# A change to a kernel

A Trainium2 kernel in raw Bass. Each change is traced through the code before it is run; then its result is given, and at the end why.

## The inputs

From the reference program:

~~~python
kernel_name = 'mk_cond_seq_d2_seqx_r2_06de17'
~~~

The reference program's inputs, by name, type and shape:

~~~text
x: float32 [8, 512, 512]
cond_2048: float32 [8, 1024]
mask_BxSx1_fk1: float32 [8, 512, 1]
L0_cond_ln_w: float32 [512]
L0_cond_ln_b: float32 [512]
L0_cond_Wq: float32 [512, 512]
L0_cond_bq: float32 [512]
L0_cond_Wk: float32 [512, 512]
L0_cond_bk: float32 [512]
L0_cond_Wv: float32 [512, 512]
L0_cond_bv: float32 [512]
L0_cond_W_emb: float32 [1024, 1024]
L0_cond_b_emb: float32 [1024]
L0_cond_ln2_w: float32 [512]
L0_cond_ln2_b: float32 [512]
L0_cond_W_out: float32 [512, 512]
L0_cond_b_out: float32 [512]
L1_cond_ln_g: float32 [512]
L1_cond_ln_b: float32 [512]
L1_cond_ada_w: float32 [1536, 1024]
L1_cond_ada_b: float32 [1536]
L1_cond_in_proj_w: float32 [2048, 512]
L1_cond_conv_w: float32 [1024, 4]
L1_cond_conv_b: float32 [1024]
L1_cond_x_proj_w: float32 [96, 1024]
L1_cond_dt_proj_w: float32 [1024, 64]
L1_cond_dt_proj_b: float32 [1024]
L1_cond_A_log: float32 [1024, 16]
L1_cond_D_param: float32 [1024]
L1_cond_out_proj_w: float32 [512, 1024]
~~~

## The kernel

This version passes the check below. Parts that the changes do not touch are left out, as marked.

~~~python
from contextlib import ExitStack
import concourse.bass as bass
from concourse import mybir
F32 = mybir.dt.float32
ALU = mybir.AluOpType
ACT = mybir.ActivationFunctionType
AX = mybir.AxisListType
P = 128
EPS = 1e-5
MASK_BIAS = 1e6
def build(nc, d):
    B, T, D = d["x"].shape
    TT, DT = T // P, D // P
    H = 8
    DH = D // H
    PAIRS = H // 2
    KC = d["cond"].shape[1]
    DI = d["w_out2"].shape[0]
    CT = DI // P
    N = 16
    R = 64
    XP = R + 2 * N
    NU = 2
    UN = N // NU
    NG = 4
    GN = N // NG
    WR = 4
    UB = CT * UN
# ... lines 29 to 35 left out
    NCOL = at
    assert NCOL == d["cols"].shape[1]
    ctx = ExitStack()
    with ctx:
        def sb(name, n):
            return ctx.enter_context(nc.sbuf_tensor(name, [P, n], F32))
        def sem(name):
            return ctx.enter_context(nc.semaphore(name))
# ... lines 44 to 81 left out
        TD = TT * D
        ARENA = 37888
        arena = sb("arena", ARENA)
        def views(*sizes):
            out, o = [], 0
            for n in sizes:
                out.append(arena[:, o:o + n])
                o += n
            assert o <= ARENA, o
            return out
# ... lines 92 to 111 left out
        work = a_work.rearrange("p (w n t) -> p w n t", w=WR, n=NU)
        xmT = [tiled(a, DT) for a in (a_xmT0, a_xmT1)]
        res, sz, dt = (tiled(a, 2) for a in (a_res, a_sz, a_dt))
        bankA = ctx.enter_context(nc.psum_tensor("bankA", [P, 4, 512], F32))
        bankB = ctx.enter_context(nc.psum_tensor("bankB", [P, 4, 512], F32))
        dA = bankA[:, :, :].rearrange("p (s n) t -> p s n t", s=2)
        dtu, ybank = bankB[:, 0, :], bankB[:, 1, :]
        gbank = [bankB[:, 2, :], bankB[:, 3, :]]
        S = {n: sem(n) for n in (
            "cols_in", "cond_in", "bc_in", "gate_b_in", "wk_in", "wq_in", "wv_in", "wo_in", "wemb_in", "wada_in", "w2_in",
            "ident_made", "sync_passed", "pre_step", "cond_act", "emb_mm", "ada_mm", "emb_col", "ada_col", "gate_row", "gate_stored", "nega",
            "x_in", "xr_in", "mask_in", "ln_step", "xn_done", "xnT_mm", "xnT_sb", "kT_mm", "kb_done", "kmax_done", "k_exp",
            "yT_mm", "sT_done", "cur0_set", "curm_set", "q_mm", "q_biased", "q_max", "q_shift", "q_exp", "q_sum", "q_rec", "wo_mm", "xr_biased",
            "x1_done", "x1_stored", "ln3_step", "ln_norm", "ln2_norm", "ln3_norm", "half_made", "xh_done", "xhT_mm", "xhT_sb", "xh_stored", "v_mm", "v_done", "mbv_done", "maskb_done", "ekt_mm", "ek_sb", "k_rec", "eqT_mm", "eqT_sb",
            "att_mm", "att_sb", "y_mm", "y_sb", "ln2_step", "yn_done",
            "dA_zeroed", "a_ready", "bx_done", "scanned", "hc_done", "reduced", "y_raw", "y_done", "dtu_done", "sp_step", "dt_done",
            "sz_done", "filled0", "filled1", "freed0", "freed1", "conv_a", "conv_tap", "u_done", "xm_in", "gbc_in",
            "xmT_done", "cur1_set", "xd_done", "bcd_stored", "o_scaled", "res_added")}
        res_in, out_stored = [sem("res_in0"), sem("res_in1")], [sem("out_stored0"), sem("out_stored1")]
        b_in, c_in = [sem(f"b_in{g}") for g in range(NG)], [sem(f"c_in{g}") for g in range(NG)]
        filled, freed = [S["filled0"], S["filled1"]], [S["freed0"], S["freed1"]]
        STEPS = [["D1", "O0", "Z1", "O1a"], ["O1b", "D2", "O2", "Z2"], ["D3", "O3", "I0", "Z3"],
                 ["D4", "I1", "I2", "I3", "Z4"], ["D5", "I4", "I5", "Z5"], ["D6", "I6", "I7", "Z6"],
                 ["D7", "P", "Z7"], ["D8", "Z8"]]
        PRODUCTS = {"D": 1, "Z": DT, "O": CT, "I": DT, "P": CT}
        def has(name, first, last):
            return not (first and name[0] == "O") and not (last and (name[0] in "IP" or name[1:] == str(CT)))
        def batch_jobs(first, last):
            return [n.rstrip("a") for step in STEPS for n in step if n[-1] != "b" and has(n.rstrip("ab"), first, last)]
        def spread(c, first, last):
            seq = []
            for n in STEPS[c]:
                name, kt = n.rstrip("ab"), PRODUCTS[n[0]]
                ks = range(kt // 2) if n[-1] == "a" else range(kt // 2, kt) if n[-1] == "b" else range(kt)
                if has(name, first, last):
                    seq += [(name, k) for k in ks]
            return [[x for n, x in enumerate(seq) if n * UN // len(seq) == k] for k in range(UN)]
        def ended(c, k, late, kinds, first, last):
            out = []
            for e, part in enumerate(spread(c, first, last)):
                out += [n for n, q in part if q == PRODUCTS[n[0]] - 1 and n[0] in kinds and min(e + late, UN - 1) == k]
            return out
        JOBS_A_BATCH = len(batch_jobs(False, False))
        number, n = {}, 0
        pre = [f"I{j}" for j in range(CT)] + ["P", "D0", "Z0"]
        for copy, jobs in (("pre", pre), ("first", batch_jobs(True, False)), ("odd", batch_jobs(False, False)),
                           ("even", batch_jobs(False, False))):
            for j in jobs:
                number[copy, j] = n
                n += 1
        n += (B // 2 - 2) * 2 * JOBS_A_BATCH
        for copy, jobs in (("last", batch_jobs(False, True)), ("post", ["O0", "O1", "O2", "O3"])):
            for j in jobs:
                number[copy, j] = n
                n += 1
        def job(copy, it, name, off=0):
            n = number[copy, name] + off
            k = n // 2
            return n % 2, (it * JOBS_A_BATCH + k if copy in ("odd", "even") else k)
        COPIES_LOOP = [("odd", 1), ("even", 2)]
        def l0_iterations(eng, body):
            body(0, False, True, True)
            body(1, True, True, True)
            with eng.Fori(2, B - 1) as i:
                body(i, True, True, True)
            body(B - 1, True, True, False)
            body(B, True, False, False)
        def l1_iterations(eng, body):
            body("first", 0, 0, 0, True, False)
            with eng.Fori(0, B // 2 - 1) as it:
                for copy, off in COPIES_LOOP:
                    body(copy, it, it * 2 + off, off % 2, False, False)
            body("last", 0, B - 1, (B - 1) % 2, False, True)
        def started(b):
            return not (isinstance(b, int) and b == 0)
        BY_LAST_USE = (1, 2, 3, 0)
        def second(b):
            return isinstance(b, int) and b == 1
        block = ctx.enter_context(nc.Block())
        @block.sync
        def _(sp_):
# ... lines 193 to 203 left out
            def second_weights():
                sp_.wait_ge(S["gate_row"], 1)
                sp_.dma_start(d["gate_d"], gate_sb[0:B, :]).then_inc(S["gate_stored"], 16)
                sp_.dma_start(w_in, d["w_in"].rearrange("(k p) n -> p k n", p=P)).then_inc(S["w2_in"], 16)
                sp_.dma_start(w_out2, d["w_out2"].rearrange("(k p) n -> p k n", p=P)).then_inc(S["w2_in"], 16)
                sp_.dma_start(w_xp, d["w_xp"].rearrange("(k p) n -> p k n", p=P)).then_inc(S["w2_in"], 16)
                sp_.dma_start(w_dt, d["w_dt"]).then_inc(S["w2_in"], 16)
            def l0(i, prev, cur_, nxt):
# ... lines 212 to 216 left out
                if prev:
                    if second(i):
                        sp_.wait_ge(S["emb_mm"], 1)
                    else:
                        sp_.wait_ge(S["x1_stored"], 16 * (i - 1))
                        sp_.sem_inc(S["sync_passed"], 1)
                        sp_.wait_ge(S["xh_done"], TT * (i - 1))
                        sp_.sem_inc(S["sync_passed"], 1)
                    sp_.dma_start(xr, d["x"][bass.ds(i - 1, 1), :, :].rearrange("a (t p) n -> p (a t) n", p=P)).then_inc(S["xr_in"], 16)
                if cur_ and not nxt:
                    sp_.wait_ge(S["v_mm"], TT * B)
                    sp_.wait_ge(S["xh_stored"], 16)
# ... lines 229 to 242 left out
            def load_xm(b, par):
                sp_.dma_start(xmT[par], d["xh"][bass.ds(b, 1), :, :].rearrange("a (m p) t -> p (a m) t", p=P)).then_inc(S["xm_in"], 16)
            def load_bc(b):
# ... lines 246 to 250 left out
                for g in range(NG):
                    rows = d["bc_d"].rearrange("n t -> (n t)").rearrange("(a m) -> a m", a=1)
                    if started(b):
                        sp_.wait_ge(S["bx_done"], UB * b - UN + 2 * (g + 1))
                        sp_.sem_inc(S["sync_passed"], 1)
                    sp_.dma_start(a_bb[:, g * GN * T:(g + 1) * GN * T], rows[:, g * GN * T:(g + 1) * GN * T].to_broadcast([P, GN * T])).then_inc(b_in[g], 16)
                    if started(b):
                        sp_.wait_ge(S["hc_done"], UB * b - UN + 2 * (g + 1))
                        sp_.sem_inc(S["sync_passed"], 1)
                    sp_.dma_start(a_cb[:, g * GN * T:(g + 1) * GN * T], rows[:, (N + g * GN) * T:(N + (g + 1) * GN) * T].to_broadcast([P, GN * T])).then_inc(c_in[g], 16)
# ... lines 261 to 280 left out
            load_bc(0)
            def l1(copy, it, b, par, first, last):
                if not last:
                    if not first:
                        sp_.wait_ge(S["reduced"], UB * b)
                        sp_.sem_inc(S["sync_passed"], 1)
                    load_xm(b + 1, 1 - par)
                if not first:
                    outputs(b - 1)
                if not last:
                    load_bc(b + 1)
            l1_iterations(sp_, l1)
# ... lines 293 to 296 left out
        def _(pe):
            def transposes(out, blocks):
                for k, blk in enumerate(blocks):
                    mm = pe.transpose(out[:, k * P:(k + 1) * P], blk, ident[:, :])
                return mm
            def product(out, lhs, rhs, kt):
                for k in range(kt):
                    mm = pe.matmul(out, lhs(k), rhs(k), start=(k == 0), stop=(k == kt - 1))
                return mm
            def conditions():
                pe.wait_ge(S["cond_act"], 1)
                pe.wait_ge(S["wemb_in"], 16)
                pe.wait_ge(S["xnT_sb"], DT)
                cv = cond[:, :].rearrange("p (k b) -> p k b", k=KC)
                for m in range(2 * DT):
                    mm = product(bankA[:, 1, m * B:(m + 1) * B], lambda k: w_emb[:, k, m * P:(m + 1) * P], lambda k: cv[:, k, :], KC)
                mm.then_inc(S["emb_mm"], 1)
                pe.wait_ge(S["wada_in"], 16)
                for m in range(2 * DT):
                    product(bankA[:, 2, m * B:(m + 1) * B], lambda k: w_ada[:, k, m * P:(m + 1) * P], lambda k: cv[:, k, :], KC)
                product(bankA[0:B, 3, :], lambda k: cv[:, k, :], lambda k: w_ada[:, k, 2 * D:3 * D], KC).then_inc(S["ada_mm"], 1)
            def next_norm(i):
                pe.wait_ge(S["xh_done"], TT * i)
                for m in BY_LAST_USE:
                    if m == 0 and not (isinstance(i, int) and i == B):
                        pe.wait_ge(S["att_sb"], 2 * (i + 1))
                    transposes(bankA[:, m, :], [xh[:, t, m * P:(m + 1) * P] for t in range(TT)]).then_inc(S["xhT_mm"], 1)
# ... lines 324 to 396 left out
            def conditions_after(pe):
                conditions()
                pe.wait_ge(S["emb_col"], 1)
                pe.wait_ge(S["ada_col"], 1)
                pe.wait_ge(S["gate_row"], 1)
            def run(copy, it, b, par, name, ks):
                bank, before = job(copy, it, name)
                out = gbank[bank]
                kind, j = name[0], int(name[1:] or 0)
                nb, npar = (0, 0) if copy == "pre" else (b + 1, 1 - par)
                if ks[0] == 0:
                    if number[copy, name] >= 2:
                        pe.wait_ge(freed[bank], before)
                    if kind == "I" and j == 0:
                        pe.wait_ge(S["xmT_done"], DT * (nb + 1))
                    elif kind == "P":
                        pe.wait_ge(S["u_done"], CT * (nb + 1))
                    elif kind == "D" and j in (0, CT):
                        pe.wait_ge(S["xd_done"], nb + 1)
                    elif kind == "O" and j == 0:
                        pe.wait_ge(S["y_done"], CT * (b + 1 if copy == "post" else b))
                for k in ks:
                    ends = dict(start=(k == 0), stop=(k == PRODUCTS[kind] - 1))
                    if kind == "I":
                        mm = pe.matmul(out, w_in[:, k, j * P:(j + 1) * P], xmT[npar][:, k, :], **ends)
                    elif kind == "P":
                        mm = pe.matmul(out[0:XP, :], w_xp[:, k, :], uy[npar][:, k, :], **ends)
                    elif kind == "D":
                        c = j % CT
                        mm = pe.matmul(out, w_dt[:, c * P:(c + 1) * P], xd[0:R, :], **ends)
                    elif kind == "Z":
                        c = j % CT
                        zp = npar if copy == "pre" or j == CT else par
                        mm = pe.matmul(out, w_in[:, k, DI + c * P:DI + (c + 1) * P], xmT[zp][:, k, :], **ends)
                    else:
                        opar = par if copy == "post" else 1 - par
                        mm = pe.matmul(out, uy[opar][:, k, j * P:(j + 1) * P], w_out2[:, k, :], **ends)
                if ks[-1] == PRODUCTS[kind] - 1:
                    mm.then_inc(filled[bank], 1)
            def whole(copy, b, par, names):
                for name in names:
                    run(copy, 0, b, par, name, range(PRODUCTS[name[0]]))
            def l1(copy, it, b, par, first, last):
                for c in range(CT):
                    parts = spread(c, first, last)
                    for k in range(UN):
                        u = UB * b + c * UN + k
                        pe.wait_ge(S["hc_done"], u + 1)
                        if k == 0 and not (first and c == 0):
                            pe.wait_ge(S["y_raw"], CT * b + c)
                        for n in range(NU):
                            mm = pe.matmul(ybank, ident[:, :], work[:, (c * UN + k) % WR, n, :],
                                           start=(k == 0 and n == 0), stop=(k == UN - 1 and n == NU - 1))
                        mm.then_inc(S["reduced"], 1)
                        for name in dict.fromkeys(n for n, _ in parts[k]):
                            run(copy, it, b, par, name, [q for n, q in parts[k] if n == name])
            pe.wait_ge(S["ident_made"], 2)
            l0_iterations(pe, l0)
            whole("pre", 0, 0, ["P", "D0", "Z0"])
            l1_iterations(pe, l1)
            whole("post", B - 1, (B - 1) % 2, [f"O{t}" for t in range(TT)])
        @block.scalar
        def _(act):
            act.wait_ge(S["cols_in"], 16)
            act.activation(neg_a[:, :], cols[:, col["a_log"]:col["a_log"] + N * CT], ACT.Exp).then_inc(S["nega"], 1)
            def normalise0(i):
                act.wait_ge(S["ln_norm"], 4 * (i + 1))
                for t in range(TT):
                    act.activation(xn[:, t, :], xn[:, t, :], ACT.Identity, scale=rstd[:, t:t + 1], bias=nmr[:, t:t + 1]).then_inc(S["xn_done"], 1)
            def xh_out(i):
                for n, m in enumerate(BY_LAST_USE):
                    act.wait_ge(S["xhT_mm"], DT * (i - 1) + n + 1)
                    if n == 0 and not second(i):
                        act.wait_ge(S["xh_stored"], 16 * (i - 1))
                    act.activation(xhT[:, m, :], bankA[:, m, :], ACT.Identity).then_inc(S["xhT_sb"], 1)
            def l0(i, prev, cur_, nxt):
                if cur_:
                    for m in range(DT):
                        if started(i) and m == 0:
                            act.wait_ge(S["v_mm"], TT * i)
                        act.wait_ge(S["xnT_mm"], DT * i + m + 1)
                        act.activation(xnT[:, m, :], bankA[:, m, :], ACT.Identity, scale=cols[:, col["ln_w"] + m:col["ln_w"] + m + 1],
                                       bias=cols[:, col["ln_b"] + m:col["ln_b"] + m + 1]).then_inc(S["xnT_sb"], 1)
                    if not started(i):
                        act.wait_ge(S["cond_in"], 16)
                        act.activation(cond[:, :], cond[:, :], ACT.Silu).then_inc(S["cond_act"], 1)
                    for m in range(DT):
                        act.wait_ge(S["kmax_done"], DT * i + m + 1)
                        act.activation(ekT[:, m, :], ekT[:, m, :], ACT.Exp, bias=nkmax[:, m:m + 1], accum_out=ksum[:, m:m + 1]).then_inc(S["k_exp"], 1)
                if prev and not cur_:
                    conv_starts(range(3))
                if prev:
                    act.wait_ge(S["cur0_set"], 2 * i)
                    for m in range(DT):
                        act.wait_ge(S["yT_mm"], DT * (i - 1) + m + 1)
                        if m == 0 and not second(i):
                            act.wait_ge(S["wo_mm"], TT * (i - 1))
                        act.activation(sT[:, m, :], bankA[:, m, :], ACT.Silu, scale=cur[:, m:m + 1], bias=cur[:, DT + m:DT + m + 1]).then_inc(S["sT_done"], 1)
                if prev and not cur_:
                    for j in range(3):
                        conv_silu(0, 0, j)
                    conv_starts(range(3, CT))
                if cur_:
# ... lines 500 to 508 left out
                if cur_:
# ... lines 510 to 514 left out
                    if nxt:
                        normalise0(i + 1)
                    else:
                        condition(0, 0)
                    act.wait_ge(S["ln2_norm"], 4 * (i + 1))
                    for t in range(TT):
                        act.activation(y_sb[:, t, :], y_sb[:, t, :], ACT.Identity, scale=rstd2[:, t:t + 1], bias=nmr2[:, t:t + 1]).then_inc(S["yn_done"], 1)
                else:
                    xh_out(i)
            def condition(b, par):
                act.wait_ge(S["cur1_set"], 2 * (b + 1))
                act.wait_ge(S["xm_in"], 16 * (b + 1))
                for m in range(DT):
                    act.activation(xmT[par][:, m, :], xmT[par][:, m, :], ACT.Identity, scale=cur[:, 3 * DT + m:3 * DT + m + 1],
                                   bias=cur[:, 4 * DT + m:4 * DT + m + 1]).then_inc(S["xmT_done"], 1)
            def conv_start(copy, it, name, b, npar):
                j = int(name[1])
                bank, before = job(copy, it, name)
                act.wait_ge(filled[bank], before + 1)
                act.activation(uy[npar][:, j, :], gbank[bank], ACT.Identity, scale=cols[:, col["conv_w"] + 4 * j + 3:col["conv_w"] + 4 * j + 4],
                               bias=cols[:, col["conv_b"] + j:col["conv_b"] + j + 1]).then_inc(S["conv_a"], 1)
            def conv_silu(b, npar, j):
                act.wait_ge(S["conv_tap"], 3 * (CT * b + j + 1))
                act.activation(uy[npar][:, j, :], uy[npar][:, j, :], ACT.Silu).then_inc(S["u_done"], 1)
            def evacuate_P(copy, it, b):
                bank, before = job(copy, it, "P")
                act.wait_ge(filled[bank], before + 1)
                if started(b):
                    act.wait_ge(S["bcd_stored"], 16 * b)
                act.activation(xd[0:XP, :], gbank[bank][0:XP, :], ACT.Identity).then_inc(S["xd_done"], 1)
                act.wait_ge(S["xd_done"], b + 1)
                act.sem_inc(freed[bank], 1)
            def softplus(copy, it, name, tile):
                bank, before = job(copy, it, name)
                c = int(name[1]) % CT
                bias = cols[:, col["dt_b"] + c:col["dt_b"] + c + 1]
                act.wait_ge(filled[bank], before + 1)
                if started(tile):
                    act.wait_ge(S["dt_done"], tile)
                    act.wait_ge(S["dtu_done"], tile)
                act.activation(dt[:, c % 2, :], gbank[bank], ACT.Relu, bias=bias)
                act.activation(sp, gbank[bank], ACT.Abs, bias=bias).then_inc(S["sp_step"], 1)
                act.wait_ge(S["sp_step"], 3 * tile + 1)
                act.sem_inc(freed[bank], 1)
                act.activation(sp, sp, ACT.Exp, scale=-1.0).then_inc(S["sp_step"], 1)
                act.wait_ge(S["sp_step"], 3 * tile + 2)
                act.activation(sp, sp, ACT.Ln, bias=1.0).then_inc(S["sp_step"], 1)
            def silu_z(copy, it, name, off, c, tile):
                bank, before = job(copy, it, name, off)
                act.wait_ge(filled[bank], before + 1)
                if not (isinstance(tile, int) and tile < 2):
                    act.wait_ge(S["y_done"], tile - 1)
                act.activation(sz[:, c % 2, :], gbank[bank], ACT.Silu).then_inc(S["sz_done"], 1)
                act.wait_ge(S["sz_done"], tile + 1)
                act.sem_inc(freed[bank], 1)
            def conv_starts(tiles):
                for j in tiles:
                    conv_start("pre", 0, f"I{j}", 0, 0)
            normalise0(0)
            l0_iterations(act, l0)
            for j in range(3, CT):
                conv_silu(0, 0, j)
            evacuate_P("pre", 0, 0)
            act.wait_ge(S["dA_zeroed"], 1)
            softplus("pre", 0, "D0", 0)
            def l1(copy, it, b, par, first, last):
                for c in range(CT):
                    tile = CT * b + c
                    for k in range(UN):
                        u = UB * b + c * UN + k
                        if k == 0:
                            act.wait_ge(S["dt_done"], tile + 1)
                        if not (first and c == 0 and k < 2):
                            act.wait_ge(S["scanned"], u - 1)
                        for n in range(NU):
                            s = neg_a[:, c * N + NU * k + n:c * N + NU * k + n + 1]
                            e = act.activation(dA[:, k % 2, n, 1:T], dt[:, c % 2, 1:T], ACT.Exp, scale=s)
                        e.then_inc(S["a_ready"], 1)
                        if k == 1:
                            silu_z(*((copy, it, "D1", -1) if c == 0 else (copy, it, f"Z{c}", 0)), c, tile)
                            if c and not last:
                                for name in [n for n in STEPS[c - 1] if n[0] == "I"]:
                                    conv_silu(b + 1, 1 - par, int(name[1]))
                        for name in ended(c, k, 2, "DIP", first, last):
                            if name[0] == "D":
                                softplus(copy, it, name, tile + 1)
                            elif name[0] == "I":
                                conv_start(copy, it, name, b + 1, 1 - par)
                            else:
                                evacuate_P(copy, it, b + 1)
                        if k == 5 and not last and c == 0:
                            condition(b + 1, 1 - par)
            l1_iterations(act, l1)
        @block.vector
        def _(dve):
            def column(name, j):
                return cols[:, col[name] + j:col[name] + j + 1]
            def moments(src, st, m_v, s, before):
                for t in range(TT):
                    e = dve.bn_stats(st[:, 6 * t:6 * t + 6], src[:, t, :])
                e.then_inc(s, 1)
                dve.wait_ge(s, before + 1)
                dve.memset(spare[:, :], 0.0)
                for t in range(TT):
                    e = dve.bn_aggr(m_v[:, 2 * t:2 * t + 2], st[:, 6 * t:6 * t + 6])
                e.then_inc(s, 1)
            dve.memset(a_att, 0.0).then_inc(S["pre_step"], 1)
            dve.wait_ge(S["x_in"], 16)
            moments(xn, stats, mv, S["ln_step"], 0)
            dve.wait_ge(S["nega"], 1)
            dve.tensor_scalar(neg_a[:, :], neg_a[:, :], -1.0, None, ALU.mult).then_inc(S["nega"], 1)
            def columns():
                v = embv[:, :].rearrange("p (m b) -> p m b", m=2 * DT)
                a = adav[:, :].rearrange("p (m b) -> p m b", m=2 * DT)
                def vec(name, n=DT):
                    return cols[:, col[name]:col[name] + n].rearrange("p (m a) -> p m a", a=1).to_broadcast([P, n, B])
# ... lines 631 to 638 left out
                by_batch = lambda x: x[:, :].rearrange("p (b m) -> p m b", b=B)
                for n, (out_scale, out_shift, scale, shift, w, b) in enumerate((
                        (scale0, shift0, v[:, 0:DT, :], v[:, DT:, :], "ln2_w", "ln2_b"),
                        (scale1, shift1, a[:, DT:, :], a[:, 0:DT, :], "g1", "b1"))):
# ... lines 643 to 649 left out
            def heads(x):
                return x.rearrange("p (h e) -> p h e", h=H)
            def spread(x, n):
                return x.rearrange("p (h a) -> p h a", a=1).to_broadcast([P, H, n])
            def l0(i, prev, cur_, nxt):
# ... lines 655 to 660 left out
                if cur_:
                    if begun:
                        dve.wait_ge(S["mbv_done"], i)
                    else:
                        dve.wait_ge(S["cols_in"], 16)
                    dve.tensor_copy(cur[:, 2 * DT:3 * DT], cols[:, bass.ds(i * TT + col["mask"], TT)]).then_inc(S["curm_set"], 1)
                    dve.wait_ge(S["mask_in"], 16 * (i + 1))
                    dve.tensor_scalar(maskrow, maskrow, 1.0, MASK_BIAS, ALU.subtract, ALU.mult).then_inc(S["maskb_done"], 1)
                    for m in range(DT):
# ... lines 670 to 675 left out
                        dve.wait_ge(S["kb_done"], DT * i + m + 1)
                        dve.tensor_reduce(nkmax[:, m:m + 1], ekT[:, m, :], AX.X, ALU.max, negate=True).then_inc(S["kmax_done"], 1)
                    for t in range(TT):
                        dve.wait_ge(S["q_mm"], TT * i + t + 1)
# ... lines 680 to 684 left out
                        dve.wait_ge(S["q_biased"], TT * i + t + 1)
                        dve.tensor_reduce(nqmax[:, t, :], heads(q_sb[:, t, :]), AX.X, ALU.max, negate=True).then_inc(S["q_max"], 1)
                if prev and not cur_:
                    for j in range(CT // 2):
                        taps("pre", 0, f"I{j}", 0, 0)
                if prev:
                    dve.wait_ge(S["xr_biased"], i)
# ... lines 692 to 696 left out
                if not cur_:
                    for j in range(CT // 2, CT):
                        taps("pre", 0, f"I{j}", 0, 0)
                    return
                dve.wait_ge(S["curm_set"], i + 1)
# ... lines 702 to 728 left out
                for t in range(TT):
                    dve.wait_ge(S["y_mm"], TT * i + t + 1)
                    dve.tensor_tensor(heads(y_sb[:, t, :]), heads(bankB[:, t, :]), spread(rqsum[:, t, :], DH), ALU.mult).then_inc(S["y_sb"], 1)
                dve.wait_ge(S["y_sb"], TT * (i + 1))
                moments(y_sb, stats2, mv2, S["ln2_step"], 2 * i)
# ... lines 734 to 736 left out
            def condition_columns(b):
                if started(b):
                    dve.wait_ge(S["xmT_done"], DT * b)
                dve.tensor_copy(cur[:, 3 * DT:4 * DT], scale1[:, bass.ds(b * DT, DT)]).then_inc(S["cur1_set"], 1)
                dve.tensor_copy(cur[:, 4 * DT:5 * DT], shift1[:, bass.ds(b * DT, DT)]).then_inc(S["cur1_set"], 1)
            def taps(copy, it, name, b, npar):
                j = int(name[1])
                bank, before = job(copy, it, name)
                dve.wait_ge(S["conv_a"], CT * b + j + 1)
                u = uy[npar][:, j, :]
                for s in range(1, 4):
                    dve.scalar_tensor_tensor(u[:, s:T], gbank[bank][:, 0:T - s], column("conv_w", 4 * j + 3 - s), u[:, s:T],
                                             ALU.mult, ALU.add).then_inc(S["conv_tap"], 1)
                    dve.wait_ge(S["conv_tap"], 3 * (CT * b + j) + s)
                dve.sem_inc(freed[bank], 1)
            def make_dtu(b, par, c):
                tile = CT * b + c
                dve.wait_ge(S["dt_done"], tile + 1)
                if c == 0:
                    dve.wait_ge(S["u_done"], CT * (b + 1))
                if c or started(b):
                    dve.wait_ge(S["bx_done"], tile * UN)
                dve.tensor_tensor(dtu, dt[:, c % 2, :], uy[par][:, c, :], ALU.mult).then_inc(S["dtu_done"], 1)
                dve.wait_ge(S["dtu_done"], tile + 1)
            def times_b(b, c, k, started_):
                u = UB * b + c * UN + k
                if started_:
                    dve.wait_ge(S["reduced"], u - WR + 1)
                if c == 0 and k % 2 == 0:
                    dve.wait_ge(b_in[k // 2], 16 * (b + 1))
                two = dtu.rearrange("p (a t) -> p a t", a=1).to_broadcast([P, NU, T])
                dve.tensor_tensor(work[:, (c * UN + k) % WR, :, :], two, b_bc[:, NU * k:NU * (k + 1), :], ALU.mult).then_inc(S["bx_done"], 1)
            def gate_y(b, par, c):
                dve.wait_ge(S["reduced"], UB * b + (c + 1) * UN)
                dve.scalar_tensor_tensor(uy[par][:, c, :], uy[par][:, c, :], column("d_par", c), ybank, ALU.mult, ALU.add).then_inc(S["y_raw"], 1)
            def output(copy, it, name, b):
                t = int(name[1])
                bank, before = job(copy, it, name)
                dve.wait_ge(filled[bank], before + 1)
                if t == 0:
                    dve.wait_ge(S["gbc_in"], 16 * (b + 1))
                n = TT * b + t
                if t or started(b):
                    dve.wait_ge(S["res_added"], n)
                dve.tensor_tensor(o_tmp, gbank[bank], gate_bc, ALU.mult).then_inc(S["o_scaled"], 1)
                dve.wait_ge(S["o_scaled"], n + 1)
                dve.sem_inc(freed[bank], 1)
            l0_iterations(dve, l0)
            dve.wait_ge(S["xhT_sb"], DT * B)
            dve.memset(dA[:, :, :, 0:1], 0.0).then_inc(S["dA_zeroed"], 1)
            make_dtu(0, 0, 0)
            times_b(0, 0, 0, False)
            def l1(copy, it, b, par, first, last):
                for c in range(CT):
                    for k in range(UN):
                        if k < UN - 1:
                            times_b(b, c, k + 1, not (first and c == 0 and k + 1 < WR))
                        elif c < CT - 1:
                            make_dtu(b, par, c + 1)
                            times_b(b, c + 1, 0, True)
                        elif not last:
                            make_dtu(b + 1, 1 - par, 0)
                            times_b(b + 1, 0, 0, True)
                        u = UB * b + c * UN + k
                        w = work[:, (c * UN + k) % WR, :, :].rearrange("p n t -> p (n t)")
                        dve.wait_ge(S["bx_done"], u + 1)
                        dve.wait_ge(S["a_ready"], u + 1)
                        dve.tensor_tensor_scan(w, dA[:, k % 2, :, :].rearrange("p n t -> p (n t)"), w, 0.0, ALU.mult, ALU.add).then_inc(S["scanned"], 1)
                        if k == 0:
                            if c > 0:
                                gate_y(b, par, c - 1)
                            elif not first:
                                gate_y(b - 1, 1 - par, CT - 1)
                        if not last and c == 0 and k == 2:
                            condition_columns(b + 1)
                        for name in ended(c, k, 1, "IO", first, last):
                            if name[0] == "I":
                                taps(copy, it, name, b + 1, 1 - par)
                            else:
                                output(copy, it, name, b - 1)
            l1_iterations(dve, l1)
            gate_y(B - 1, (B - 1) % 2, CT - 1)
            for t in range(TT):
                output("post", 0, f"O{t}", B - 1)
        @block.gpsimd
        def _(pool):
            pool.memset(ident[:, :], 0.0).then_inc(S["ident_made"], 1)
            pool.wait_ge(S["ident_made"], 1)
            pool.affine_select(out=ident[:, :], in_=ident[:, :], compare_op=ALU.not_equal, fill=1.0, base=0,
                               pattern=[[-1, P]], channel_multiplier=1).then_inc(S["ident_made"], 1)
            pool.memset(minus_half[:, :], -0.5).then_inc(S["half_made"], 1)
            pool.memset(eps_col[:, :], EPS).then_inc(S["half_made"], 1)
            pool.memset(zero_col[:, :], 0.0).then_inc(S["half_made"], 1)
            pool.wait_ge(S["half_made"], 3)
            def norm_factors(m_v, rs, nm, made, s, n):
                pairs = m_v[:, :].rearrange("p (t two) -> p t two", two=2)
                pool.wait_ge(made, 2 * (n + 1))
                pool.tensor_tensor(var_eps[:, :], pairs[:, :, 1], eps_col[:, :], ALU.add).then_inc(s, 1)
                pool.wait_ge(s, 4 * n + 1)
                pool.tensor_tensor(rs[:, :], var_eps[:, :], minus_half[:, :], ALU.pow).then_inc(s, 1)
                pool.wait_ge(s, 4 * n + 2)
                pool.tensor_tensor(nm[:, :], pairs[:, :, 0], rs[:, :], ALU.mult).then_inc(s, 1)
                pool.wait_ge(s, 4 * n + 3)
                pool.tensor_tensor(nm[:, :], zero_col[:, :], nm[:, :], ALU.subtract).then_inc(s, 1)
# ... lines 841 to 859 left out
                if prev:
                    norm_factors(mv3, rstd3, nmr3, S["ln3_step"], S["ln3_norm"], i - 1)
                if nxt:
                    norm_factors(mv, rstd, nmr, S["ln_step"], S["ln_norm"], i + 1)
                if cur_:
                    norm_factors(mv2, rstd2, nmr2, S["ln2_step"], S["ln2_norm"], i)
            l0_iterations(pool, l0)
            def add_dt(tile, c):
                pool.wait_ge(S["sp_step"], 3 * (tile + 1))
                pool.tensor_tensor(dt[:, c % 2, :], dt[:, c % 2, :], sp, ALU.add).then_inc(S["dt_done"], 1)
            def gate(b, par, c):
                tile = CT * b + c
                pool.wait_ge(S["y_raw"], tile + 1)
                pool.wait_ge(S["sz_done"], tile + 1)
                pool.tensor_tensor(uy[par][:, c, :], uy[par][:, c, :], sz[:, c % 2, :], ALU.mult).then_inc(S["y_done"], 1)
            def residual(b, t):
                pool.wait_ge(S["o_scaled"], TT * b + t + 1)
                pool.wait_ge(res_in[t % 2], 16 * (2 * b + t // 2 + 1))
                pool.tensor_tensor(res[:, t % 2, :], res[:, t % 2, :], o_tmp, ALU.add).then_inc(S["res_added"], 1)
            add_dt(0, 0)
            def l1(copy, it, b, par, first, last):
                for c in range(CT):
                    for k in range(UN):
                        u = UB * b + c * UN + k
                        pool.wait_ge(S["scanned"], u + 1)
                        if c == 0 and k % 2 == 0:
                            pool.wait_ge(c_in[k // 2], 16 * (b + 1))
                        w = work[:, (c * UN + k) % WR, :, :]
                        pool.tensor_tensor(w, w, c_bc[:, NU * k:NU * (k + 1), :], ALU.mult).then_inc(S["hc_done"], 1)
                        if k == 0:
                            if c > 0:
                                gate(b, par, c - 1)
                            elif not first:
                                gate(b - 1, 1 - par, CT - 1)
                        for name in ended(c, k, 3, "D", first, last):
                            add_dt(CT * b + c + 1, (c + 1) % CT)
                        for name in ended(c, k, 2, "O", first, last):
                            residual(b - 1, int(name[1]))
            l1_iterations(pool, l1)
            gate(B - 1, (B - 1) % 2, CT - 1)
            for t in range(TT):
                residual(B - 1, t)
IN = ("x", "mask", "cond", "cols", "wk", "wq", "wv", "wo", "bq", "bv", "b_out", "w_emb", "w_ada", "gate_b",
      "w_in", "w_out2", "w_xp", "w_dt")
def kernel(**inputs):
    import numpy as np
    import concourse.bacc as bacc
    from concourse.bass_utils import run_bass_kernel_spmd
    a = {k: np.asarray(v) for k, v in inputs.items()}
    L0, L1 = "L0_cond_", "L1_cond_"
    def col(v):
        return v.reshape(-1, 128).T
    def col2(w):
        return w.reshape(-1, 128, w.shape[1]).transpose(1, 0, 2).reshape(128, -1)
    B, T, D = a["x"].shape
    cols = np.concatenate([
        col(a[L0 + "ln_w"]), col(a[L0 + "ln_b"]), col(a[L0 + "bk"]), col(a[L0 + "b_emb"]), col(a[L0 + "ln2_w"]),
        col(a[L0 + "ln2_b"]), col(a[L1 + "ln_g"]), col(a[L1 + "ln_b"]), col(a[L1 + "ada_b"]), col2(a[L1 + "conv_w"]),
# ... lines 918 to 929 left out
    for name in IN:
        arrays[name] = np.ascontiguousarray(arrays[name])
        d[name] = nc.dram_tensor("in_" + name, arrays[name].shape, F32, kind="ExternalInput").ap()
    d["out"] = nc.dram_tensor("out", (B, T, D), F32, kind="ExternalOutput").ap()
    d["x1"] = nc.dram_tensor("x1_d", (B, T, D), F32, kind="Internal").ap()
    d["xh"] = nc.dram_tensor("xh_d", (B, D, T), F32, kind="Internal").ap()
    d["bc_d"] = nc.dram_tensor("bc_d", (32, T), F32, kind="Internal").ap()
    d["gate_d"] = nc.dram_tensor("gate_d", (B, D), F32, kind="Internal").ap()
# ... lines 938 to 941 left out
~~~

## The check

Each version is built for the chip and then run in the instruction-level simulator with its race detector on. The run must end, and the outputs must be finite and agree with the reference within bounds. A version can fail by a data race, a semaphore race, a deadlock, NaN or inf, wrong values, a read of memory that it has not written, or a refusal by the build. The simulator fills memory that was never written with NaN and refuses most reads of bytes that still belong to an earlier tile. The race detector takes semaphore waits and drains, with what follows from them, as order. Queue order serves between TensorE's matmuls and transposes, except in the row-tile case below; on another engine it does not order a compute instruction's write after an earlier compute instruction's read, whatever the distance. It also counts as data races, when nothing orders them, two engines on one PSUM bank and 32-partition quadrant, reads included; two matmuls from different row tiles of one tiling mode into one bank and quadrant; and two Pool instructions in which different Q7 cores both read or both write the same 16 partitions, the cores being counted from each operand's start partition. A wait on an engine's compute instruction covers its earlier compute instructions. Most reads of SBUF or PSUM bytes last written under another tensor's name are refused, padding included.

## Change 1, to the kernel above

~~~diff
--- before.py
+++ after.py
@@ -130,9 +130,9 @@
         res_in, out_stored = [sem("res_in0"), sem("res_in1")], [sem("out_stored0"), sem("out_stored1")]
         b_in, c_in = [sem(f"b_in{g}") for g in range(NG)], [sem(f"c_in{g}") for g in range(NG)]
         filled, freed = [S["filled0"], S["filled1"]], [S["freed0"], S["freed1"]]
-        STEPS = [["D1", "O0", "Z1", "O1a"], ["O1b", "D2", "O2", "Z2"], ["D3", "O3", "I0", "Z3"],
-                 ["D4", "I1", "I2", "I3", "Z4"], ["D5", "I4", "I5", "Z5"], ["D6", "I6", "I7", "Z6"],
-                 ["D7", "P", "Z7"], ["D8", "Z8"]]
+        STEPS = [["D1", "Z1", "O0", "O1a"], ["D2", "O1b", "Z2", "O2"], ["D3", "Z3", "O3", "I0"],
+                 ["D4", "Z4", "I1", "I2", "I3"], ["D5", "Z5", "I4", "I5"], ["D6", "Z6", "I6", "I7"],
+                 ["D7", "Z7", "P"], ["D8", "Z8"]]
         PRODUCTS = {"D": 1, "Z": DT, "O": CT, "I": DT, "P": CT}
         def has(name, first, last):
             return not (first and name[0] == "O") and not (last and (name[0] in "IP" or name[1:] == str(CT)))
@@ -146,11 +146,15 @@
                 if has(name, first, last):
                     seq += [(name, k) for k in ks]
             return [[x for n, x in enumerate(seq) if n * UN // len(seq) == k] for k in range(UN)]
-        def ended(c, k, late, kinds, first, last):
-            out = []
-            for e, part in enumerate(spread(c, first, last)):
-                out += [n for n, q in part if q == PRODUCTS[n[0]] - 1 and n[0] in kinds and min(e + late, UN - 1) == k]
+        def read_at(late, kinds, first, last):
+            out = [[] for _ in range(UB)]
+            for c in range(CT):
+                for e, part in enumerate(spread(c, first, last)):
+                    for name, k in part:
+                        if k == PRODUCTS[name[0]] - 1 and name[0] in kinds:
+                            out[min(c * UN + e + late, UB - 1)].append(name)
             return out
+        DVE_AHEAD, ACT_AHEAD, POOL_AHEAD = 3, 4, 3
         JOBS_A_BATCH = len(batch_jobs(False, False))
         number, n = {}, 0
         pre = [f"I{j}" for j in range(CT)] + ["P", "D0", "Z0"]
@@ -578,6 +582,8 @@
             act.wait_ge(S["dA_zeroed"], 1)
             softplus("pre", 0, "D0", 0)
             def l1(copy, it, b, par, first, last):
+                reads = read_at(ACT_AHEAD, "DIP", first, last)
+                convs = read_at(DVE_AHEAD, "I", first, last)
                 for c in range(CT):
                     tile = CT * b + c
                     for k in range(UN):
@@ -590,18 +596,18 @@
                             s = neg_a[:, c * N + NU * k + n:c * N + NU * k + n + 1]
                             e = act.activation(dA[:, k % 2, n, 1:T], dt[:, c % 2, 1:T], ACT.Exp, scale=s)
                         e.then_inc(S["a_ready"], 1)
-                        if k == 1:
-                            silu_z(*((copy, it, "D1", -1) if c == 0 else (copy, it, f"Z{c}", 0)), c, tile)
-                            if c and not last:
-                                for name in [n for n in STEPS[c - 1] if n[0] == "I"]:
-                                    conv_silu(b + 1, 1 - par, int(name[1]))
-                        for name in ended(c, k, 2, "DIP", first, last):
+                        for name in reads[c * UN + k]:
                             if name[0] == "D":
                                 softplus(copy, it, name, tile + 1)
                             elif name[0] == "I":
                                 conv_start(copy, it, name, b + 1, 1 - par)
                             else:
                                 evacuate_P(copy, it, b + 1)
+                        if k == 4:
+                            silu_z(*((copy, it, "D1", -1) if c == 0 else (copy, it, f"Z{c}", 0)), c, tile)
+                            for unit in range(max(0, c * UN + k - UN), c * UN + k):
+                                for name in convs[unit]:
+                                    conv_silu(b + 1, 1 - par, int(name[1]))
                         if k == 5 and not last and c == 0:
                             condition(b + 1, 1 - par)
             l1_iterations(act, l1)
@@ -787,6 +793,7 @@
             make_dtu(0, 0, 0)
             times_b(0, 0, 0, False)
             def l1(copy, it, b, par, first, last):
+                reads = read_at(DVE_AHEAD, "IO", first, last)
                 for c in range(CT):
                     for k in range(UN):
                         if k < UN - 1:
@@ -797,19 +804,19 @@
                         elif not last:
                             make_dtu(b + 1, 1 - par, 0)
                             times_b(b + 1, 0, 0, True)
+                        if k == 2:
+                            if c > 0:
+                                gate_y(b, par, c - 1)
+                            elif not first:
+                                gate_y(b - 1, 1 - par, CT - 1)
                         u = UB * b + c * UN + k
                         w = work[:, (c * UN + k) % WR, :, :].rearrange("p n t -> p (n t)")
                         dve.wait_ge(S["bx_done"], u + 1)
                         dve.wait_ge(S["a_ready"], u + 1)
                         dve.tensor_tensor_scan(w, dA[:, k % 2, :, :].rearrange("p n t -> p (n t)"), w, 0.0, ALU.mult, ALU.add).then_inc(S["scanned"], 1)
-                        if k == 0:
-                            if c > 0:
-                                gate_y(b, par, c - 1)
-                            elif not first:
-                                gate_y(b - 1, 1 - par, CT - 1)
                         if not last and c == 0 and k == 2:
                             condition_columns(b + 1)
-                        for name in ended(c, k, 1, "IO", first, last):
+                        for name in reads[c * UN + k]:
                             if name[0] == "I":
                                 taps(copy, it, name, b + 1, 1 - par)
                             else:
@@ -878,6 +885,8 @@
                 pool.tensor_tensor(res[:, t % 2, :], res[:, t % 2, :], o_tmp, ALU.add).then_inc(S["res_added"], 1)
             add_dt(0, 0)
             def l1(copy, it, b, par, first, last):
+                dts = read_at(ACT_AHEAD + 2, "D", first, last)
+                outs = read_at(POOL_AHEAD, "O", first, last)
                 for c in range(CT):
                     for k in range(UN):
                         u = UB * b + c * UN + k
@@ -886,14 +895,14 @@
                             pool.wait_ge(c_in[k // 2], 16 * (b + 1))
                         w = work[:, (c * UN + k) % WR, :, :]
                         pool.tensor_tensor(w, w, c_bc[:, NU * k:NU * (k + 1), :], ALU.mult).then_inc(S["hc_done"], 1)
-                        if k == 0:
+                        if k == 2:
                             if c > 0:
                                 gate(b, par, c - 1)
                             elif not first:
                                 gate(b - 1, 1 - par, CT - 1)
-                        for name in ended(c, k, 3, "D", first, last):
+                        for _ in dts[c * UN + k]:
                             add_dt(CT * b + c + 1, (c + 1) % CT)
-                        for name in ended(c, k, 2, "O", first, last):
+                        for name in outs[c * UN + k]:
                             residual(b - 1, int(name[1]))
             l1_iterations(pool, l1)
             gate(B - 1, (B - 1) % 2, CT - 1)
~~~

### Trace

1. Hunks in order.
- STEPS: each Z but Z8 moves up to follow D (in step 1, behind O1b). This alters some job numbers, hence the PSUM bank (`gbank`, bankB 2 or 3) or the `filled`/`freed` counts of those jobs.
- `ended` becomes `read_at`: a job ended at batch unit e is read at e + late, clamped only at UB-1. The constants are 3 (DVE), 4 (ACT) and 3 (Pool).
- ACT: softplus, conv_start and evacuate_P now come from `reads`. `silu_z` moves from k == 1, ahead of the reads, to k == 4, behind them. conv_silu follows a window over `convs`. This touches sz, dt, sp, uy and xd.
- DVE: gate_y moves from k == 0 after the scan to k == 2 before it (ybank, uy, y_raw). Taps and output come from `reads`.
- Pool: gate moves to k == 2, add_dt to e + 6 and residual to e + 3.

2. Constants. UN = N // NU = 8. The job names give CT = 8 and D = 512 gives DT = 4, so UB = 64. PE at unit p waits `hc_done` u + 1, then at k == 0 `y_raw` (not at c == 0 of the first batch), then performs the ybank products, then that unit's jobs. Could gate_y at k == 2 starve PE at (c,0)? times_b(8c+3), issued in DVE iteration 8c+2, needs `reduced` >= 8c, and gate_y needs 8c. PE has already posted 8c when it waits. The wait closes.

3. How far other engines run while PE is stuck in the jobs of unit p. There `reduced` = p + 1. times_b(u+1) needs `reduced` >= u - 2, so DVE passes it through u = p + 3. ACT iteration u needs `scanned` >= u - 1, so ACT reaches p + 5 at most, provided nothing in its own queue blocks. The lateness of 3 and 4 fits this window when taken alone.

4. Numbers in the first batch. `pre` is I0..I7, P, D0, Z0, numbered 0..10. In `first`, `has` drops every O. So the new order is D1 11, Z1 12, D2 13, Z2 14, D3 15, Z3 16, I0 17, D4 18, Z4 19. The bank is n % 2, and a job waits for `freed[bank]` >= n // 2, which is the release of job n - 2. The c == 0 silu_z name (D1, -1) is number 10, Z0, as intended.

5. First trip, c = 0. The sequence is D1, Z1 (5 products), at k = 0, 1, 3, 4, 6. D1 needs D0 freed; softplus did that before the loop. Z1 at unit 1 needs Z0 freed, by silu_z at ACT unit 4. That iteration first runs softplus D1 (0 + 4 = 4), whose `filled` was posted at PE unit 0. Then silu_z runs and Z1 proceeds. Unit 4 is p + 3, so it is reachable.

6. c = 1. D2 (13) needs D1 (11), freed at ACT unit 4. Z2 (14) starts at unit 9 and needs Z1 (12), freed by silu_z at unit 12. Before it, softplus D2 (8 + 4 = 12) needs D2 filled, and PE did D2 at unit 8. No cycle here.

7. c = 2. The sequence is D3, Z3, I0, 9 products. D3 (15) needs D2 (13), freed at unit 12. Z3 (16) starts at n = 1, 8 // 9 = 0, hence unit 16, and needs Z2 (14), freed by silu_z at unit 20 = p + 4. ACT 20 needs `scanned` 19, that is units through 18 = p + 2. Softplus D3 precedes it in that iteration and D3 is filled. Its `dt_done` >= 3 comes from Pool unit 14 and its `dtu_done` >= 3 from DVE unit 15. It passes. I0 (17) starts at unit 20 and needs D3 (15), freed in the same ACT iteration. I0 ends at unit 23.

8. I0's reads. taps sits at DVE 26 and conv_start at ACT 27, so does DVE wait for a later ACT unit in vain? `if not (first and c == 0 and k < 2)` makes ACT 27 wait `scanned` 26, posted by unit 25, and the scan of 26 precedes the taps anyway. ACT reaches conv_start and posts `conv_a`, so this closes.

9. c = 3. D4 is product 0, at PE unit 24. D4 is number 18, bank 0, so `pe.wait_ge(freed[bank], before)` asks `freed[0]` >= 9. The even jobs before it are 0, 2, ..., 16, nine in all, so the release of Z3 (16) is required. Who releases Z3? Only `silu_z` with f"Z{c}" at c == 3, k == 4, which is ACT unit 28.

10. What ACT does earlier in unit 28. `reads[28]` holds D4, because its last product is in unit 24 and ACT_AHEAD is 4. The loop `for name in reads[c * UN + k]` stands before `if k == 4`, so softplus("first", D4) comes first and does `act.wait_ge(filled[bank], before + 1)`, `filled[0]` >= 10. That tenth increment is D4's own matmul. PE waits for Z3's release before D4, and ACT waits for D4 before it releases Z3.

11. Can another increment break the cycle? `freed[0]` is raised by evacuate_P, softplus, silu_z, taps and output, once per bank-0 job. Every earlier bank-0 job has already contributed (Z0, Z1's and Z2's silu_z among them), and jobs beyond 18 cannot run before PE passes D4. PE is one instruction stream, and the Trainium skill's architecture page says each engine has its own stream and meets the others only through semaphores. So nothing overtakes the wait. Before the change the order was D3, I0, Z3: D4's predecessor in the bank was I0, released by taps, which explains why this wait was harmless.

12. A later batch, briefly: D1, Z1, O0, O1 take consecutive numbers, so O1 needs Z1's release. O1a starts at unit 6, while Z1's silu_z is at unit 12, beyond p + 5 = 11. That is a second hang, met later.

13. Other moves before unit 28. Pool gate at (c,2) waits `y_raw` and `sz_done`, the latter posted at (c-1,4). Softplus overwrites dt and sp only behind `dt_done` and `dtu_done`. silu_z overwrites sz behind `y_done` once tile reaches 2. No unordered access shows on these. The omitted load_bc and outputs lines do not enter the cycle.

14. Weighing: the cycle of D4 and Z3 in the first batch, unit 24 on PE against unit 28 on ACT, holds on every schedule and is met before the O1 hang. The forecast is that the run stops there, with PE on `freed0` and ACT on `filled0`.

Verdict before the run: it deadlocks (chance of passing: 3 in 100).

### Result

The version deadlocked.

~~~text
DeadlockException: Deadlock detected!
simulate(): machine quiescent with 49 timeline(s) still parked — deadlock:
  core 0 I-1712: parked on SemWait { wait: SyncWait { sync_type: semaphore, id: 186, ant_name: Some("freed0"), wait_mode: sem_ge_imm, wait_value: Some(9), wait_reg: None }, receive_overhead_ns: 29 }
  core 0 I-183: parked on SemWait { wait: SyncWait { sync_type: semaphore, id: 195, ant_name: Some("xd_done"), wait_mode: sem_ge_imm, wait_value: Some(2), wait_reg: None }, receive_overhead_ns: 0 }
  core 0 I-3820: parked on SemWait { wait: SyncWait { sync_type: semaphore, id: 184, ant_name: Some("filled0"), wait_mode: sem_ge_imm, wait_value: Some(10), wait_reg: None }, receive_overhead_ns: 4 }
  core 0 I-6428: parked on SemWait { wait: SyncWait { sync_type: semaphore, id: 177, ant_name: Some("reduced"), wait_mode: sem_ge_imm, wait_value: Some(26), wait_reg: None }, receive_overhead_ns: 7 }
[cut]
~~~

## Trying a fix

Steps 9 and 10 found it. I-1712 is PE's wait `freed0` >= 9 before D4; I-3820 is ACT's `filled0` >= 10 for softplus D4, queued before Z3's `silu_z`. Z3's release must follow its own completion in PE order; this also cures step 12.

~~~diff
--- before.py
+++ after.py
@@ -583,5 +583,5 @@
             softplus("pre", 0, "D0", 0)
             def l1(copy, it, b, par, first, last):
-                reads = read_at(ACT_AHEAD, "DIP", first, last)
+                reads = read_at(ACT_AHEAD, "DZIP", first, last)
                 convs = read_at(DVE_AHEAD, "I", first, last)
                 for c in range(CT):
@@ -600,4 +600,7 @@
                             if name[0] == "D":
                                 softplus(copy, it, name, tile + 1)
+                            elif name[0] == "Z":
+                                z = int(name[1])
+                                silu_z(copy, it, name, 0, z % CT, CT * b + z)
                             elif name[0] == "I":
                                 conv_start(copy, it, name, b + 1, 1 - par)
@@ -605,5 +608,6 @@
                                 evacuate_P(copy, it, b + 1)
                         if k == 4:
-                            silu_z(*((copy, it, "D1", -1) if c == 0 else (copy, it, f"Z{c}", 0)), c, tile)
+                            if first and c == 0:
+                                silu_z(copy, it, "D1", -1, c, tile)
                             for unit in range(max(0, c * UN + k - UN), c * UN + k):
                                 for name in convs[unit]:
~~~

Each Z is now read at ACT unit e + 4, in PE's completion order, so Z3 (ended in unit 22) is released at 26 before D4's softplus at 28. Later Z1 ends in unit 1 and is released at 5, before O1 starts at 6. Z8 is clamped to 63. The risk is the two `sz` slots: Z of tile n waits for the gate of tile n - 2, which Pool reaches by then. Left-out lines keep some doubt. Chance of passing: 85 in 100.

The patched version passed the check.

The run confirms that the job waits close in simulation; the patched version was not run on a chip. It cures the fault. The forecast's "ended in unit 22" and "released at 26" are false: Z3's last product falls in unit 19 and its read in ACT unit 23. Only the `silu_z` place at k == 4 is given up, for every Z but Z0. Putting `silu_z` ahead of the reads there would free D4 but not O1.

## Why change 1 failed

The rule comes from the code's own waits: a job may start only after the job two before it is released, so the releasing engine must not first wait, directly or through another engine, for the later job or for anything that PE posts only after it.

In the kernel before change 1 this was doubly kept: `taps` released D4's predecessor in the bank, and `silu_z` at k == 1 stood ahead of the reads.

A chip would hang as well: the Trainium skill's page on hangs lists an unsatisfiable set of semaphore waits as a cause.

The trace in hindsight. The forecast of the trace was right, and steps 9 and 10 decided it. The result also bears out step 3's window: with p = 24, DVE passes unit 27 and parks in 28 on `reduced`.

Step 12's second hang recounts correctly: O1a's first product is n = 13 of 17, unit 6, and ACT unit 12 lies beyond 11. It was not run, since the first batch stops earlier. The patched version does not have it: Z1 is read at ACT unit 5 of such a batch.

The findings in steps 9 to 12 rest on printed lines.

To carry over. When jobs that share alternating banks are reordered, recompute each job's number and the job two before it, then check that the engine releasing that one does not first wait, in its own stream, for the job that needs the release, nor for a count that cannot rise until that job has run, as `scanned` in step 12.
